# Post-norm transformer block: relative-position attention followed by a GELU feed-forward

A Trainium2 kernel in raw Bass, and a series of changes to it. Each change is traced through the code, then its result is given.

The kernel runs in three parts: projections to queries, keys and values in DRAM scratch, an attention part over groups of `HG` = 2 heads, and the output projection with normalisation and feed-forward. The attention part is a software pipeline of steps, each with `UNITS` = 16 units in 8 pairs. PE makes band products up to three steps ahead, "looks" (scores for the row maximum) `LOOK_AHEAD` units ahead, and the scores of the current step. ACT copies bands and computes exponentials, SP writes band chunks to `band_scr`, the pool queue reads them back skewed into `band` and negates the maxima, and DVE reduces the looks. Semaphores order it all: `s_b[m]` counts band reads, `s_seen` counts, once per head, the looks that DVE has read from the three slots of `ring_ps`, and `s_rm`, `s_mm`, `s_turn` and `s_tc` carry the row maxima from DVE to the pool queue, PE, ACT and SP.

## The inputs

The reference program's inputs, by name, type and shape:

~~~text
L0_attn_q: float32 [8, 1024, 256]
L0_attn_in_proj_weight: float32 [768, 256]
L0_attn_in_proj_bias: float32 [768]
L0_attn_out_w: float32 [256, 256]
L0_attn_out_b: float32 [256]
L0_attn_rel_pe: float32 [129, 16]
L0_ffn_w1: float32 [1024, 256]
L0_ffn_b1: float32 [1024]
L0_ffn_w2: float32 [256, 1024]
L0_ffn_b2: float32 [256]
~~~

## The kernel

This version passes the check below. Parts that the changes do not touch are left out, as marked.

~~~python
from contextlib import ExitStack
import concourse.bass as bass
from concourse import mybir
F32 = mybir.dt.float32
F32R = mybir.dt.float32r
ALU = mybir.AluOpType
ACT = mybir.ActivationFunctionType
AX_X = mybir.AxisListType.X
P = 128
TERM_Q = (0, 0, 1)
TERM_K = (1, 0, 0)
TERMS = len(TERM_Q)
PARTS = 2
def flat(ap, offset, dims):
    return bass.AP(tensor=ap.tensor, offset=ap.offset + offset, ap=[list(d) for d in dims])
def over(ap, count, at):
    dims = [list(d) for d in ap.ap]
    return bass.AP(tensor=ap.tensor, offset=ap.offset, ap=dims[:at] + [[0, count]] + dims[at:])
def post_ln_block(nc, x, w_in, b_in, w_out, b_out, rel, w1, b1, w2, b2, out):
    B, T, E = x.shape
    R, D = rel.shape
    H = E // D
    HID = w1.shape[0]
    REACH = R // 2
    NT = T // P
    HG = 2
    NG = H // HG
    G = B * NG
    KE = E // P
    KH = HID // P
    VC = D + 1
    PAD = 32
    HALF = REACH
    ROWS = TERMS * D
    QROWS = ROWS + 2
    ROW_TILE = P // HG
    SLOTS = 4
    RIGHT = NT - 2
    KCOLS = (RIGHT + NT + 1) * P
    EPS = 1e-5
    assert R == P + 1 and QROWS <= ROW_TILE and KE == 2 and T == 1024
    outer = ExitStack()
    with outer:
        def sem_in(ctx, name):
            return ctx.enter_context(nc.semaphore(name))
        def sb_in(ctx, name, shape, dt):
            return ctx.enter_context(nc.sbuf_tensor(name, shape, dt))
        q_scr = nc.dram_tensor("q_scr", [PARTS, G, HG * D, T], F32).ap()
        k_scr = nc.dram_tensor("k_scr", [PARTS, G, HG * D, KCOLS], F32).ap()
        v_scr = nc.dram_tensor("v_scr", [G, P, NT * HG * VC], F32).ap()
        BAND_ROW = 3 * P
        band_scr = nc.dram_tensor("band_scr", [SLOTS * HG * NT * P + 1, BAND_ROW], F32).ap()
        o_scr = nc.dram_tensor("o_scr", [B, H, 2, PAD, T // 2], F32).ap()
        inverse_scr = nc.dram_tensor("inverse_scr", [B * T // 512, H, 512], F32).ap()
# ... lines 55 to 65 left out
        TOK = 512
        TT = TOK // P
        HM = P // D
        SPREAD = P // H
        EARLY = 2
# ... lines 71 to 86 left out
        def load_queries(eng, i, c):
            for h in range(HG):
                r0 = h * ROW_TILE
                part = [q_scr[p, i * SLOTS + c, h * D:(h + 1) * D] for p in range(PARTS)]
                eng.dma_start(queries[r0:r0 + 2 * D, c % SLOTS].bitcast(F32),
                              over(part[0], 2, 0)).then_inc(s_q[c % SLOTS], 16)
                eng.dma_start(queries[r0 + 2 * D:r0 + 3 * D, c % SLOTS].bitcast(F32),
                              part[1]).then_inc(s_q[c % SLOTS], 16)
        def load_heads(sp, it, raw):
            a, b = it % EARLY, it // EARLY
            weights = o_scr[b, :, a, D, :]
            sp.dma_start(sums[:, a], weights.rearrange("h (c t) -> h c t", c=SPREAD)).then_inc(s_sums[a], 16)
            for m in range(KE):
                sp.dma_start(raw[:, a, m], o_scr[b, m * HM:(m + 1) * HM, a, 0:D, :]).then_inc(s_heads[a], 16)
        def load_residual(sp, it, raw):
            sp.dma_start(raw[:, it % EARLY], x_rows[it * TOK:(it + 1) * TOK, :]
                         .rearrange("(j p) e -> p j e", p=P)).then_inc(s_xin[it % EARLY], 16)
        def spread_inverse(sp, it, wide):
            a = it % EARLY
            sp.wait_ge(s_rec, it + 1)
            sp.dma_start(inverse_scr[it].rearrange("h (c t) -> h c t", c=SPREAD), inverse[:, a]).then_inc(s_invw[a], 16)
            sp.wait_ge(s_invw[a], 16 * (it // EARLY + 1))
            for m in range(KE):
                sp.dma_start(wide[:, a, m], over(inverse_scr[it, m * HM:(m + 1) * HM, :], D, 1)).then_inc(s_inv[a], 16)
        def invert(dve, it):
            a = it % EARLY
            dve.wait_ge(s_sums[a], 16 * (it // EARLY + 1))
            if it >= EARLY:
                dve.wait_ge(s_invw[a], 16 * (it // EARLY))
            nc.vector.reciprocal(inverse[:, a], sums[:, a]).then_inc(s_rec, 1)
        with ExitStack() as ctx:
            def sb(name, shape, dt):
                return sb_in(ctx, name, shape, dt)
            def sem(name):
                return sem_in(ctx, name)
# ... lines 122 to 129 left out
            bank = [ctx.enter_context(nc.psum_tensor(f"bank{i}", [P, 512], F32)) for i in range(8)]
# ... lines 131 to 169 left out
            PRODUCTS = 12
            token = sb("token", [P, 2], F32)
            STORES = 2 * PARTS + PARTS + 1
            s_passed = sem("waits_passed1")
            s_turned = sem("x_turned")
            s_job = sem("product_ready")
# ... lines 176 to 180 left out
            def key_pieces(half):
                if half == 0:
                    return [(0, HALF, RIGHT * P, bk_right), (HALF, 512, RIGHT * P, bk_left), (2 * P, 512, -2 * P, bk_right)]
                return [(0, 512, RIGHT * P + 512, bk_left), (0, 512, 512 - 2 * P, bk_right)]
# ... lines 185 to 199 left out
            FIRST_SIGN, LAST_JOB = 5, len(jobs) - 1
            block = ctx.enter_context(nc.Block())
            @block.sync
            def _(sp):
# ... lines 204 to 224 left out
                with sp.Fori(0, B // 2) as i:
                    for a in range(2):
                        b = i * 2 + a
                        def rows_of(scr, c):
                            return scr[c, bass.ds(b * NG, NG)].rearrange("g r t -> (g r) t").rearrange(
                                "(m p) t -> p m t", p=P)
                        sp.wait_ge(s_lo, b * 8 + 12)
                        sp.sem_inc(s_passed, 1)
                        for c in range(PARTS):
                            sp.dma_start(rows_of(k_scr, c)[:, :, 0:KCOLS - P],
# ... lines 235 to 238 left out
                        sp.wait_ge(s_vev, b * 4 + 8)
                        sp.sem_inc(s_passed, 1)
                        sp.dma_start(v_scr[bass.ds(b * NG, NG)].rearrange("g p c -> p g c"),
                                     v_s[:, a].rearrange("p g n h d -> p g (n h d)")).then_inc(s_store[a], 16)
                        sp.wait_ge(s_lo, b * 8 + 16)
                        sp.sem_inc(s_passed, 1)
                        for c in range(PARTS):
                            sp.dma_start(rows_of(q_scr, c), q_parts[:, a, c].bitcast(F32)).then_inc(s_store[a], 16)
# ... lines 247 to 253 left out
                def evacuate(n):
                    src, dst = jobs[n]
                    act.wait_ge(s_tr, n + 1)
                    nc.scalar.activation(dst, bank[n % 8][:, 0:len(src) * P], ACT.Copy).then_inc(s_eva, 1)
# ... lines 258 to 331 left out
                def evacuate(n):
                    src, dst = jobs[n]
                    dve.wait_ge(s_tr, n + 1)
                    nc.vector.tensor_copy(dst, bank[n % 8][:, 0:len(src) * P]).then_inc(s_evd, 1)
# ... lines 336 to 363 left out
                        def low_part(dst, src, hi, bias):
                            return nc.vector.scalar_tensor_tensor(out=dst, in0=src, scalar=bias, in1=hi.bitcast(F32),
                                                                  op0=ALU.add, op1=ALU.subtract)
# ... lines 367 to 407 left out
                def turn_weights(n):
                    src, dst = jobs[n]
                    for j, a in enumerate(src):
                        last = nc.tensor.transpose(bank[n % 8][:, j * P:(j + 1) * P], a, ident[:])
                    last.then_inc(s_tr, 1)
# ... lines 413 to 462 left out
                            shift = HALF if what == 0 else 0
                            for m in range(2):
                                for half in range(2):
                                    dst = free_bank()
                                    for kt in range(KE):
                                        c0 = shift + half * 512
                                        last = nc.tensor.matmul(dst[:, :],
                                                                wT[:, kt, what * E + m * P:what * E + (m + 1) * P],
                                                                xT[:, a, kt, c0:c0 + 512],
                                                                start=(kt == 0), stop=(kt == KE - 1))
                                    last.then_inc(s_job, 1)
                                    job += 1
                pe.wait_ge(s_w, 16 * 2)
                pe.wait_ge(s_lo, 8 * B + 8)
                for n in range(FIRST_SIGN, len(jobs)):
                    if n == FIRST_SIGN:
                        pe.wait_ge(s_sgn, 1)
                    if n == FIRST_SIGN + 4:
                        pe.wait_ge(s_sgn, 2)
                    if n == LAST_JOB:
                        pe.wait_ge(s_src, 2)
                    if n >= 12:
                        pe.wait_ge(s_evd if n % 2 else s_eva, (n - 8) // 2 + 1)
                    turn_weights(n)
        with ExitStack() as ctx:
            def sb(name, shape, dt):
                return sb_in(ctx, name, shape, dt)
            def sem(name):
                return sem_in(ctx, name)
            QT = 4
            UNITS = 2 * NT
            CH = NT
            NM = NT // 2
            LOOK_AHEAD = 24
            BAND_STEPS = 3
            BANDS_OUT = 4
            NARROW = P + 2
            BY_ACT = 10
            PROBS = 8
            LOWEST = -3.0e38
            RING = 3
            LOOPS = (G - 4) // SLOTS
            FIRST, LAST = 1, 1 + LOOPS * SLOTS
            VCOLS = NT * HG * VC
            LOADS = 2 * HG
            READS = (2, 1, 1, 3)
            assert NT == 2 * QT and LAST <= G - 3
            keys = sb("keys", [P, SLOTS, KCOLS], F32R)
            values = sb("values", [P, SLOTS, VCOLS + P // 4], F32)
            band_all = sb("band_all", [P, 2 * P + SLOTS * NT * HG * 2 * P], F32)
            no_band = band_all[:, 0:2 * P]
            band = band_all[:, 2 * P:].rearrange("p (a m h e c) -> p a m h e c", a=SLOTS, m=NM, h=HG, e=2)
            band_out = carried[:].rearrange("p (a h e c) -> p a h e c", a=BANDS_OUT, h=HG, e=2)
            early_raw = band[:, 0, 0:NM // 2].rearrange("p m h e c -> p (m h e c)").rearrange(
                "p (a m t) -> p a m t", a=EARLY, m=KE)
            early_wide = band[:, 0, NM // 2:NM].rearrange("p m h e c -> p (m h e c)").rearrange(
                "p (a m t) -> p a m t", a=EARLY, m=KE)
            early_x = band[:, 1, 0:NM // 2].rearrange("p m h e c -> p (m h e c)").rearrange(
                "p (a t e) -> p a t e", a=EARLY, t=TT)
            probs = sb("probs", [P, PROBS, HG, 512], F32)
            partial_max = sb("partial_max", [P, 2, HG, QT, 2], F32)
            row_max = sb("row_max", [P, HG, 2, QT], F32)
            negative = sb("negative", [P, HG, 2, QT], F32)
            negative_parts = sb("negative_parts", [P, HG, PARTS, 2, QT], F32)
            zero = sb("zero", [P, HG, 2, QT], F32)
            minus_max = sb("minus_max", [HG * PARTS * NT, P], F32R)
            weighted_s = sb("weighted_s", [P, 2, 512], F32)
            ones = sb("ones", [2, 512], F32)
            token = sb("token2", [P, 2], F32)
            weigh_ps = [ctx.enter_context(nc.psum_tensor(f"weigh_ps{a}", [P, HG, 512], F32)) for a in range(2)]
            ring_ps = ctx.enter_context(nc.psum_tensor("ring_ps", [P, RING, 512], F32))
            sum_ps = ctx.enter_context(nc.psum_tensor("sum_ps", [P, 512], F32))
            s_set = sem("constants_set")
            s_one = sem("ones_in")
            s_k = [sem(f"keys_in{a}") for a in range(SLOTS)]
            s_v = [sem(f"values_in{a}") for a in range(SLOTS)]
            s_bp = sem("band_product_ready")
            s_be = sem("band_product_read")
            s_bf = sem("band_ends_filled")
            s_bw = [sem(f"band_written{a}") for a in range(BANDS_OUT)]
            s_b = [sem(f"band_in{m}") for m in range(NM)]
            s_look = sem("look_ready")
            s_seen = sem("look_read")
            s_rm = sem("row_max_ready")
            s_neg = sem("minus_max_ready")
            s_passed = sem("waits_passed")
            s_mm = sem("minus_max_split")
            s_turn = sem("minus_max_turned")
            s_tc = sem("minus_max_copied")
            s_min = [sem(f"minus_max_in{a}") for a in range(SLOTS)]
            s_sc = sem("scores_ready")
            s_pr = sem("probs_ready")
            s_av = sem("weighted_block_ready")
            s_ws = sem("weighted_sum_copied")
            s_ho = [sem(f"weighted_sum_stored{a}") for a in range(2)]
            def looks_at(step, u):
                return 0 <= step * UNITS + u + LOOK_AHEAD < G * UNITS
            TURN_AT = 10
            def turns_at(step, u):
                return u == TURN_AT and 0 <= step + 1 < G
            def bands_at(step, m):
                return 0 <= band_index(step, m) < G * NT
            def look_index(step, u):
                return step * UNITS + u + LOOK_AHEAD
            def band_index(step, m):
                return (step + BAND_STEPS) * NT + m - QT
            def turn_index(step, u):
                return step + 1
            def weighed(m):
                return (2 * m + 1, 2 * m) if m > QT else (2 * m, 2 * m + 1)
            def position(step, m, part):
                return step * UNITS + 2 * m + part
            START = BAND_STEPS
            slot_of, before = {}, {}
            look_heads = {}
            weigh_of, weigh_before = {}, {}
            LOOK_SLOTS = (((0, 1), (2, 0)), ((1, 2), (0, 2)))
            weighs = 0
            in_slot, in_weigh = [None] * RING, [None] * 2
            def occupy(what, slot):
                slot_of[what], before[what] = slot, in_slot[slot]
                in_slot[slot] = what
            for step in range(-START, G):
                for m in range(NT):
                    for u in (2 * m, 2 * m + 1):
                        if turns_at(step, u):
                            occupy(("turn", turn_index(step, u)), 1)
                        if looks_at(step, u):
                            n = look_index(step, u)
                            look_heads[n] = (1, 0) if u % 2 == 0 and (m % 2 == 0) != turns_at(step, u) else (0, 1)
                            slots = LOOK_SLOTS[m % 2][u % 2]
                            for h in look_heads[n]:
                                occupy(("look", HG * n + h), slots[h])
                    for what, filled in ((("scores", position(step, m, 0)), step >= 0),
# ... lines 597 to 601 left out
                        weighs += 1
            def cnt(i, per_step, value):
                return i * (SLOTS * per_step) + value
            def key_tile(n, tile):
                return RIGHT + n if n <= tile + 1 else n - 2
            block = ctx.enter_context(nc.Block())
            def load_keys(eng, i, c):
                for h in range(HG):
                    r0 = h * ROW_TILE
                    part = [k_scr[p, i * SLOTS + c, h * D:(h + 1) * D] for p in range(PARTS)]
                    eng.dma_start(keys[r0:r0 + D, c % SLOTS].bitcast(F32), part[1]).then_inc(s_k[c % SLOTS], 16)
                    eng.dma_start(keys[r0 + D:r0 + 3 * D, c % SLOTS].bitcast(F32),
                                  over(part[0], 2, 0)).then_inc(s_k[c % SLOTS], 16)
            def load_values(eng, i, c):
                eng.dma_start(values[:, c % SLOTS, 0:VCOLS], v_scr[i * SLOTS + c]).then_inc(s_v[c % SLOTS], 16)
            def band_base(c, m):
                return (c % SLOTS * NM + m) * HG * 2 * P * BAND_ROW + P
            @block.sync
            def _(sp):
                def write_bands(i, n):
                    c, m = n // NM, n % NM
                    if n < BY_ACT:
                        sp.wait_ge(s_be, 2 * n + 2)
                    else:
                        sp.wait_ge(s_bf, cnt(i, NM, n + 1 - BY_ACT))
                    sp.dma_start(flat(band_scr, band_base(c, m), [[BAND_ROW, P], [P * BAND_ROW, HG * 2], [1, 2 * P]]),
                                 band_out[:, n % BANDS_OUT].rearrange("p h e c -> p (h e) c")
                                 ).then_inc(s_bw[n % BANDS_OUT], 16)
                def load_minus_max(i, step):
                    c = step + 1
                    sp.wait_ge(s_tc, cnt(i, 1, c + 1))
                    for h in range(HG):
                        r0 = h * ROW_TILE + ROWS
# ... lines 635 to 638 left out
                def store_sums(i, c):
                    sp.wait_ge(s_ws, cnt(i, 1, c + 1))
                    rows = o_scr.rearrange("b h g r t -> (b h g r) t")
                    sp.dma_start(rows[bass.ds((i * SLOTS + c) * P, P)], weighted_s[:, c % 2]).then_inc(s_ho[c % 2], 16)
                def unit(i, step, u):
                    m = u // 2
                    if turns_at(step, u):
                        load_minus_max(i, step)
                    if u == 5 and step > 0:
                        store_sums(i, step - 1)
                    if u % 4 == 3:
                        chunk = band_index(step, m) // 2
                        if 0 <= chunk < G * NM:
                            write_bands(i, chunk)
                sp.wait_ge(s_set, 5)
                for h in range(HG):
# ... lines 655 to 658 left out
                for step in range(-START, FIRST):
                    for u in range(UNITS):
                        unit(0, step, u)
                with sp.Fori(0, LOOPS) as i:
                    for k in range(SLOTS):
                        for u in range(UNITS):
                            unit(i, FIRST + k, u)
                for step in range(LAST, G):
                    for u in range(UNITS):
                        unit(0, step, u)
                    if step == G - 2:
                        sp.wait_ge(s_sc, 2 * UNITS * (G - 3))
                        for a in range(2):
                            sp.wait_ge(s_ho[a], 16 * (NG // 2 + 1))
                        for it in range(EARLY):
                            load_heads(sp, it, early_raw)
                        for it in range(EARLY):
                            spread_inverse(sp, it, early_wide)
                        sp.wait_ge(s_sc, 2 * UNITS * (G - 2))
                        for it in range(EARLY):
                            load_residual(sp, it, early_x)
# ... lines 680 to 683 left out
            def _(pool):
                def read_bands(i, n):
                    c, m = n // NM, n % NM
                    pool.wait_ge(s_bw[n % BANDS_OUT], cnt(i, 16 * NM // BANDS_OUT, 16 * (n // BANDS_OUT + 1)))
                    pool.sem_inc(s_passed, 1)
                    def read(e, c0, c1, offset):
                        pool.dma_start(band[:, c % SLOTS, m, :, e, c0:c1],
                                     flat(band_scr, band_base(c, m) + e * P * BAND_ROW + offset,
                                          [[BAND_ROW - 1, P], [2 * P * BAND_ROW, HG], [1, c1 - c0]])
                                     ).then_inc(s_b[m], 16)
                    if m == 0:
                        read(0, HALF, 2 * P, HALF)
                        read(1, 0, 2 * P, 0)
                    elif m == NM - 1:
                        read(0, 0, 2 * P, 0)
                        read(1, 0, P, 0)
                        read(1, P, P + HALF, 2 * P)
                    else:
                        pool.dma_start(band[:, c % SLOTS, m].rearrange("p h e c -> p (h e) c"),
                                     flat(band_scr, band_base(c, m), [[BAND_ROW - 1, P], [P * BAND_ROW, HG * 2], [1, 2 * P]])
                                     ).then_inc(s_b[m], 16)
                def minus_maxima(i, step):
                    c = step + 1
                    pool.wait_ge(s_rm, cnt(i, 2, 2 * c + 2))
                    nc.gpsimd.tensor_tensor(negative[:], zero[:], row_max[:], ALU.subtract)
                    nc.gpsimd.tensor_tensor(negative_parts[:, :, 0].bitcast(F32R), zero[:], row_max[:],
                                            ALU.subtract).then_inc(s_neg, 1)
                    pool.wait_ge(s_neg, cnt(i, 1, c + 1))
                    nc.gpsimd.tensor_tensor(negative_parts[:, :, 1], negative[:], negative_parts[:, :, 0],
                                            ALU.subtract).then_inc(s_mm, 1)
                def fill_ends(i, step, quarter):
                    n = (step + BAND_STEPS) * NM + quarter - 2
                    if BY_ACT <= n < G * NM:
                        pool.wait_ge(s_be, cnt(i, NT, 2 * n + 2))
                        pool.sem_inc(s_passed, 1)
                        tiles = 1 if n % NM == NM - 1 else 2
                        out = band_out[:, n % BANDS_OUT, :, 0:tiles]
                        last = None
                        for e in range(tiles):
                            end = out[:, :, e, P]
                            last = nc.gpsimd.tensor_copy(out[:, :, e, NARROW:2 * P],
                                                         flat(end, 0, [end.ap[0], end.ap[1], [0, P - 2]]))
                        last.then_inc(s_bf, 1)
                def read_chunk(i, step, quarter):
                    chunk = (step + BAND_STEPS) * NM + quarter - 3
                    if 0 <= chunk < G * NM:
                        read_bands(i, chunk)
                def step_of(i, step):
                    if 0 <= step and step + 3 < G:
                        if step > 0:
                            pool.wait_ge(s_sc, cnt(i, 2 * UNITS, step * 2 * UNITS))
                        load_queries(pool, i, step + 3)
                    read_chunk(i, step, 0)
                    fill_ends(i, step, 0)
                    if 0 <= step and step + 3 < G:
                        if step > 0:
                            pool.wait_ge(s_av, cnt(i, NT, step * NT))
                        load_keys(pool, i, step + 3)
                        load_values(pool, i, step + 3)
                    fill_ends(i, step, 1)
                    if 0 <= step + 1 < G:
                        minus_maxima(i, step)
                    read_chunk(i, step, 1)
                    if step == -2:
                        load_queries(pool, 0, 2)
                    fill_ends(i, step, 2)
                    read_chunk(i, step, 2)
                    if step == -2:
                        load_keys(pool, 0, 1)
                        load_values(pool, 0, 0)
                    fill_ends(i, step, 3)
                    read_chunk(i, step, 3)
                    if step == -1:
                        load_keys(pool, 0, 2)
                        load_values(pool, 0, 1)
                        load_values(pool, 0, 2)
                for a in range(2):
                    nc.gpsimd.memset(token[:, a:a + 1], 0.0).then_inc(s_ho[a], 16)
                load_keys(pool, 0, 0)
                nc.gpsimd.memset(no_band, 0.0).then_inc(s_set, 1)
                nc.gpsimd.memset(ones[:], 1.0).then_inc(s_set, 1)
                nc.gpsimd.memset(zero[:], 0.0).then_inc(s_set, 1)
                nc.gpsimd.memset(band[:, :, 0, :, 0, 0:HALF], 0.0).then_inc(s_set, 1)
                nc.gpsimd.memset(band[:, :, NM - 1, :, 1, P + HALF:2 * P], 0.0).then_inc(s_set, 1)
                nc.gpsimd.memset(values[:, :, VCOLS:], 0.0).then_inc(s_set, 1)
                pool.wait_ge(s_set, 6)
                for step in range(-START, FIRST):
                    step_of(0, step)
                with pool.Fori(0, LOOPS) as i:
                    for k in range(SLOTS):
                        step_of(i, FIRST + k)
                for step in range(LAST, G):
                    step_of(0, step)
                for it in range(EARLY):
                    pool.wait_ge(s_heads[it], 16 * KE)
                    pool.wait_ge(s_inv[it], 16 * KE)
                    nc.gpsimd.tensor_tensor(heads[:, it], early_raw[:, it], early_wide[:, it], ALU.mult).then_inc(s_hn, 1)
                for it in range(EARLY):
                    pool.wait_ge(s_xin[it], 16)
                    nc.gpsimd.tensor_tensor(x_bo[:, it], early_x[:, it], over(bo_row[:], TT, 1), ALU.add).then_inc(s_xb, 1)
            @block.scalar
            def _(act):
                def copy_sums(i, c):
                    act.wait_ge(s_av, cnt(i, NT, (c + 1) * NT))
                    act.wait_ge(s_ho[c % 2], cnt(i, 8, 16 * (c // 2 + 1)))
                    nc.scalar.activation(weighted_s[:, c % 2], sum_ps[:], ACT.Copy).then_inc(s_ws, 1)
                def copy_band(i, n):
                    chunk, e = n // 2, n % 2
                    act.wait_ge(s_bp, cnt(i, NT, n + 1))
                    if e == 0 and chunk >= BANDS_OUT:
                        act.wait_ge(s_bw[chunk % BANDS_OUT], cnt(i, 16 * NM // BANDS_OUT, 16 * (chunk // BANDS_OUT)))
                    product, kept = weigh_ps[weigh_of["band", n]], band_out[:, chunk % BANDS_OUT, :, e]
                    width = 2 * P if n % NT == NT - 1 else NARROW
                    if chunk < BY_ACT and width == NARROW:
                        end = product[:, :, P]
                        nc.scalar.activation(kept[:, :, NARROW:2 * P], flat(end, 0, [end.ap[0], end.ap[1], [0, P - 2]]),
                                             ACT.Copy)
                    nc.scalar.activation(kept[:, :, 0:width], product[:, :, 0:width], ACT.Copy).then_inc(s_be, 1)
                def copy_turned(i, n):
                    act.wait_ge(s_turn, cnt(i, 1, n + 1))
                    nc.scalar.activation(minus_max[:], ring_ps[0:HG * PARTS * NT, slot_of["turn", n], 0:P],
                                         ACT.Copy).then_inc(s_tc, 1)
                def expo(i, step, m, part):
                    at = position(step, m, part)
                    u = weighed(m)[part]
                    act.wait_ge(s_sc, cnt(i, 2 * UNITS, 2 * (at + 1)))
                    nc.scalar.activation(probs[:, u % PROBS], weigh_ps[weigh_of["scores", at]][:],
                                         ACT.Exp).then_inc(s_pr, 1)
                def pair(i, step, m):
                    if turns_at(step, 2 * m):
                        copy_turned(i, turn_index(step, 2 * m))
                    if step >= 0:
                        expo(i, step, m, 0)
                    if m == 1 and step > 0:
                        copy_sums(i, step - 1)
                    if bands_at(step, m):
# ... lines 820 to 834 left out
            def _(dve):
                def look(i, n):
                    c, li = n // UNITS, n % UNITS
                    tile, half = li // 2, li % 2
                    g, e = tile // QT, tile % QT
                    if half == 0:
                        reads = 16 * READS[tile // 2]
                        if tile % 2 == 0:
                            dve.wait_ge(s_b[tile // 2], cnt(i, reads, (c + 1) * reads))
                            dve.sem_inc(s_passed, 1)
                        dve.wait_ge(s_look, cnt(i, HG * UNITS, HG * (n + 1)))
                        first, second = slot_of["look", HG * n], slot_of["look", HG * n + 1]
                        nc.vector.reduce_max(partial_max[:, g, :, e, 0], ring_ps[:, first:second + 1],
                                             AX_X).then_inc(s_seen, HG)
                        if li % NT == 0 and n > 0:
                            row_maxima(i, n)
                        return
                    for h in range(HG):
                        dve.wait_ge(s_look, cnt(i, HG * UNITS, HG * n + h + 1))
                        dve.sem_inc(s_passed, 1)
                        mine = band[:, c % SLOTS, tile // 2, h, tile % 2]
                        bias = flat(no_band, 0, [mine.ap[0], [mine.offset - no_band.offset, 2], [1, 2 * P]])
                        both = ring_ps[:, slot_of["look", HG * n + h]].rearrange("p (a c) -> p a c", a=2)
                        nc.vector.tensor_tensor_reduce(out=both, in0=both, in1=bias, scale=1.0, scalar=LOWEST,
                                                       op0=ALU.add, op1=ALU.max, accum_out=partial_max[:, g, h, e, 1:2]
                                                       ).then_inc(s_seen, 1)
                def row_maxima(i, n):
                    g = (n // NT - 1) % 2
                    dve.wait_ge(s_seen, cnt(i, HG * UNITS, HG * n))
                    nc.vector.tensor_reduce(row_max[:, :, g], partial_max[:, g], AX_X, ALU.max).then_inc(s_rm, 1)
                def unit(i, step, u):
                    if looks_at(step, u):
                        look(i, look_index(step, u))
                    if look_index(step, u) == G * UNITS:
                        row_maxima(i, G * UNITS)
                dve.wait_ge(s_set, 5)
                for step in range(-START, G):
                    for u in range(UNITS):
                        unit(0, step, u)
                for it in range(EARLY):
                    invert(dve, it)
            @block.tensor
            def _(pe):
                def query_rows(c, h, rows, c0, c1):
                    return queries[h * ROW_TILE:h * ROW_TILE + rows, c % SLOTS, c0:c1]
                def key_rows(c, h, rows, c0, c1):
                    return keys[h * ROW_TILE:h * ROW_TILE + rows, c % SLOTS, c0:c1]
                def wait_for(i, reader):
                    if reader:
                        kind, n = reader
                        if kind == "look":
                            pe.wait_ge(s_seen, cnt(i, HG * UNITS, seen_count(n)))
                        elif kind == "turn":
                            pe.wait_ge(s_tc, cnt(i, 1, n + 1))
                        elif kind == "scores":
                            pe.wait_ge(s_pr, cnt(i, UNITS, n + 1))
                        else:
                            pe.wait_ge(s_be, cnt(i, NT, n + 1))
                def seen_count(n):
                    return n // HG * HG + HG if n // HG % 2 == 0 else n + 1
                def ring_bank(i, what):
                    wait_for(i, before[what])
                    return ring_ps[:, slot_of[what]]
# ... lines 898 to 912 left out
                def look(i, n, h):
                    c, li = n // UNITS, n % UNITS
                    tile, half = li // 2, li % 2
                    if li == 0 and h == look_heads[n][0]:
                        pe.wait_ge(s_k[c % SLOTS], i * (16 * LOADS) + 16 * LOADS * (c // SLOTS + 1))
                    dst = ring_bank(i, ("look", HG * n + h))
# ... lines 919 to 922 left out
                def turn_max(i, n):
                    pe.wait_ge(s_mm, cnt(i, 1, n + 1))
                    dst = ring_bank(i, ("turn", n))
                    nc.tensor.transpose(dst[0:HG * PARTS * NT, 0:P],
                                        negative_parts[:].rearrange("p h c g t -> p (h c g t)"),
                                        ident[:]).then_inc(s_turn, 1)
# ... lines 929 to 962 left out
                def weighted(i, c, n):
                    pe.wait_ge(s_pr, cnt(i, UNITS, c * UNITS + 2 * n + 2))
                    if n == 0:
                        pe.wait_ge(s_v[c % SLOTS], i * 16 + 16 * (c // SLOTS + 1))
                        if c > 0:
                            pe.wait_ge(s_ws, cnt(i, 1, c))
                    for h in range(HG):
                        for g in range(2):
# ... lines 971 to 975 left out
                def lagging(i, step, m):
                    if m >= 2 and step >= 0:
                        weighted(i, step, m - 2)
                    elif step > 0:
                        weighted(i, step - 1, NT - 2 + m)
# ... lines 981 to 1018 left out
        with ExitStack() as ctx:
            def sb(name, shape, dt):
                return sb_in(ctx, name, shape, dt)
            def sem(name):
                return sem_in(ctx, name)
            IT = B * T // TOK
            HALVES = 2
            SKIPS = 4
            assert KH == 2 * TT and T == 2 * TOK and IT >= 4 and TT == 2 * HALVES
            inverse_wide = sb("inverse_wide", [P, 2, KE, TOK], F32)
            heads_raw = sb("heads_raw", [P, 2, KE, TOK], F32)
# ... lines 1030 to 1049 left out
            att_ps = ctx.enter_context(nc.psum_tensor("att_ps", [P, TT, E], F32))
            turn_ps = ctx.enter_context(nc.psum_tensor("turn_ps", [P, KE, TOK], F32))
            hid_ps = [ctx.enter_context(nc.psum_tensor(f"hid_ps{a}", [P, TOK], F32)) for a in range(2)]
            out_ps = ctx.enter_context(nc.psum_tensor("out_ps", [P, TT, E], F32))
# ... lines 1054 to 1081 left out
            def _(sp):
                for it in range(EARLY, IT):
                    sp.wait_ge(s_rec, it - 1)
                    sp.wait_ge(s_xb, it - 1)
                    sp.wait_ge(s_hn, it - 1)
                    load_heads(sp, it, heads_raw)
                    load_residual(sp, it, x_in)
                    spread_inverse(sp, it, inverse_wide)
            @block.gpsimd
            def _(pool):
                def divide(it):
                    a = it % 2
                    pool.wait_ge(s_heads[a], 32 * (it // 2 + 1))
                    pool.wait_ge(s_inv[a], 32 * (it // 2 + 1))
                    if it >= 2:
                        pool.wait_ge(s_att, it - 1)
                    nc.gpsimd.tensor_tensor(heads[:, a], heads_raw[:, a], inverse_wide[:, a],
                                            ALU.mult).then_inc(s_hn, 1)
                def residual(it):
                    a = it % 2
                    pool.wait_ge(s_xin[a], 16 * (it // 2 + 1))
                    if it >= 2:
                        pool.wait_ge(s_y, it - 1)
                    nc.gpsimd.tensor_tensor(x_bo[:, a], x_in[:, a], over(bo_row[:], TT, 1), ALU.add).then_inc(s_xb, 1)
                def skip(it):
                    pool.wait_ge(s_x1, it + 1)
                    if it >= SKIPS:
                        pool.wait_ge(s_z, it - SKIPS + 1)
                    nc.gpsimd.tensor_tensor(x1_b2[:, it % SKIPS], x1[:, it % 2], over(b2_row[:], TT, 1),
                                            ALU.add).then_inc(s_x1b, 1)
                def add_skip(it):
                    pool.wait_ge(s_zp, HALVES * (it + 1))
                    pool.wait_ge(s_x1b, it + 1)
                    nc.gpsimd.tensor_tensor(z[:, it % 2], z[:, it % 2], x1_b2[:, it % SKIPS], ALU.add).then_inc(s_z, 1)
# ... lines 1116 to 1154 left out
            def _(dve):
                def scale(it, half):
                    dve.wait_ge(s_ff, HALVES * it + half + 1)
                    if it >= 2 and half == 0:
                        dve.wait_ge(s_fin, it - 1)
                    t = slice(half * HALVES, (half + 1) * HALVES)
                    nc.vector.tensor_tensor(z[:, it % 2, t], out_ps[:, t], over(alpha2_row[:], TT // HALVES, 1),
                                            ALU.mult).then_inc(s_zp, 1)
                def low_part(it, j):
                    count = it * KH + (j + 1)
                    dve.wait_ge(s_g, count)
                    if j == 0 and it >= 2:
                        dve.wait_ge(s_ff, HALVES * (it - 1))
                    nc.vector.tensor_tensor(hidden[:, it % 2, 1, j], gelu[:, j % 2], hidden[:, it % 2, 0, j].bitcast(F32),
                                            ALU.subtract).then_inc(s_lo, 1)
                def split_x1T(it):
                    dve.wait_ge(s_xh, it + 1)
                    nc.vector.tensor_tensor(x1T[:, it % 2, 1], turn_ps[:], x1T[:, it % 2, 0].bitcast(F32),
                                            ALU.subtract).then_inc(s_x1T, 1)
                def add_residual(it):
                    dve.wait_ge(s_att, it + 1)
                    dve.wait_ge(s_xb, it + 1)
                    if it >= 1:
                        dve.wait_ge(s_x1, it)
                    nc.vector.tensor_tensor(y[:], att_ps[:], x_bo[:, it % 2], ALU.add).then_inc(s_y, 1)
# ... lines 1180 to 1206 left out
                def z_shift_of(it):
                    dve.wait_ge(s_zd, it + 1)
                    if it >= 1:
                        dve.wait_ge(s_fin, it)
                    nc.vector.scalar_tensor_tensor(out=z_shift[:], in0=z_mv[:, :, 0], scalar=-1.0, in1=z_rstd[:],
                                                   op0=ALU.mult, op1=ALU.mult).then_inc(s_shift, 1)
# ... lines 1213 to 1249 left out
            def _(act):
                def gelus(it, js):
                    for j in js:
                        count = it * KH + (j + 1)
                        act.wait_ge(s_h, count)
                        if count > 2:
                            act.wait_ge(s_lo, count - 2)
                        if j == 0 and it >= 2:
                            act.wait_ge(s_ff, HALVES * (it - 1))
                        nc.scalar.activation(gelu[:, j % 2], hid_ps[j % 2][:], ACT.Gelu, bias=b1_col[:, j:j + 1],
# ... lines 1260 to 1262 left out
                def copy_turned(it):
                    act.wait_ge(s_turn, it + 1)
                    nc.scalar.activation(x1T[:, it % 2, 0], turn_ps[:], ACT.Copy).then_inc(s_xh, 1)
# ... lines 1266 to 1274 left out
                def store(it):
                    a = it % 2
                    act.wait_ge(s_fin, it + 1)
                    act.dma_start(out_rows[it * TOK:(it + 1) * TOK, :].rearrange("(j p) e -> p j e", p=P),
                                  fin[:, a]).then_inc(s_out[a], 16)
# ... lines 1280 to 1294 left out
            def _(pe):
# ... lines 1296 to 1326 left out
                def layer2(it, t, c):
                    if c == 0:
                        if t == 0:
                            pe.wait_ge(s_g, (it + 1) * KH)
                        if t % HALVES == 0 and it >= 1:
                            pe.wait_ge(s_zp, HALVES * (it - 1) + t // HALVES + 1)
                    elif t == 0:
# ... lines 1334 to 1352 left out
_INS = ['L0_attn_q', 'L0_attn_in_proj_weight', 'L0_attn_in_proj_bias', 'L0_attn_out_w', 'L0_attn_out_b',
        'L0_attn_rel_pe', 'L0_ffn_w1', 'L0_ffn_b1', 'L0_ffn_w2', 'L0_ffn_b2']
_OUTS = [((8, 1024, 256), 'float32')]
def kernel(**inputs):
# ... lines 1357 to 1362 left out
    for name in _INS:
        a = _np.ascontiguousarray(inputs[name])
        arrays[f"in_{name}_dram"] = a
        args.append(nc.dram_tensor(f"in_{name}_dram", a.shape, _mybir.dt.from_np(a.dtype), kind="ExternalInput").ap())
    for i, (shape, dtype) in enumerate(_OUTS):
        dt = _mybir.dt.from_np(_np.dtype(dtype))
        args.append(nc.dram_tensor(f"out_{i}_dram", shape, dt, kind="ExternalOutput").ap())
# ... lines 1370 to 1374 left out
~~~

## The check

Each version is built for the chip and then run in the instruction-level simulator with its race detector on. The run must end, and the outputs must be finite and agree with the reference within bounds. A version can fail by a data race (a PSUM bank conflict among them), a semaphore race, a deadlock, NaN or inf, wrong values, a read of memory that it has not written, or a refusal by the build. The simulator fills memory that was never written with NaN and refuses most reads of bytes that still belong to an earlier tile.

## Change 1, to the kernel above

~~~diff
--- before.py
+++ after.py
@@ -493,7 +493,7 @@
             UNITS = 2 * NT
             CH = NT
             NM = NT // 2
-            LOOK_AHEAD = 24
+            LOOK_AHEAD = 22
             BAND_STEPS = 3
             BANDS_OUT = 4
             NARROW = P + 2
@@ -557,7 +557,7 @@
             s_ho = [sem(f"weighted_sum_stored{a}") for a in range(2)]
             def looks_at(step, u):
                 return 0 <= step * UNITS + u + LOOK_AHEAD < G * UNITS
-            TURN_AT = 10
+            TURN_AT = 12
             def turns_at(step, u):
                 return u == TURN_AT and 0 <= step + 1 < G
             def bands_at(step, m):
@@ -726,6 +726,9 @@
                         last.then_inc(s_bf, 1)
                 def read_chunk(i, step, quarter):
                     chunk = (step + BAND_STEPS) * NM + quarter - 3
+                    if chunk >= NM and (step <= 0 or quarter == 0) and chunk < G * NM:
+                        pool.wait_ge(s_seen, cnt(i, HG * UNITS, HG * (4 * (chunk - NM) + 1)))
+                        pool.sem_inc(s_passed, 1)
                     if 0 <= chunk < G * NM:
                         read_bands(i, chunk)
                 def step_of(i, step):
@@ -741,17 +744,19 @@
                         load_keys(pool, i, step + 3)
                         load_values(pool, i, step + 3)
                     fill_ends(i, step, 1)
-                    if 0 <= step + 1 < G:
-                        minus_maxima(i, step)
                     read_chunk(i, step, 1)
                     if step == -2:
                         load_queries(pool, 0, 2)
                     fill_ends(i, step, 2)
+                    if 0 <= step + 1 < G:
+                        minus_maxima(i, step)
                     read_chunk(i, step, 2)
                     if step == -2:
                         load_keys(pool, 0, 1)
                         load_values(pool, 0, 0)
                     fill_ends(i, step, 3)
+                    if step == -2:
+                        pool.wait_ge(s_seen, HG)
                     read_chunk(i, step, 3)
                     if step == -1:
                         load_keys(pool, 0, 2)
~~~

The change lowers `LOOK_AHEAD` to 22, moves `TURN_AT` to 12, calls `minus_maxima` after `fill_ends` of quarter 2, and adds `s_seen` waits in the pool queue. Two things are to be checked: whether every `read_bands` adds to `s_b[m]` only after the `look` of that chunk's predecessor has passed its wait, and whether `turn_max` gets `s_mm` without a cycle through `fill_ends`.

Look 4k waits on `s_b` for chunk k, and its `reduce_max` brings `s_seen` to 2(4k+1). `read_chunk` asks for that count of chunk - 4 in every step up to 0, and at quarter 0 later; `cnt` adds 128 per trip, four steps of 16 looks. In step s ≥ 1, quarter 1 reads chunk 4s+10, whose predecessor's look is 16s+24, at unit 2. Look 16s+25 puts its second head into slot 2 behind it, so PE waits in pair 1 for `s_seen` at 2(16s+25). `fill_ends` of quarter 1 waits for band 8s+23, of pair 3. Quarters 2 and 3 stand behind `minus_maxima`, whose `s_rm` count 2s+4 is added inside look 16s+32. Each read is therefore ordered after its predecessor's look.

`minus_maxima` of step s needs look 16s+32, now at unit 10. That look needs chunk 4s+8 and its keys, both issued in step s-1. The `s_seen` waits ahead of `minus_maxima` name look 16s+24, at unit 2, or looks of step s-1, whose chunks and turn the pool queue has already served. `fill_ends` of quarter 2, where it acts, needs band 8s+25, of pair 5. The turn at unit 12 lies in pair 6, behind both, so `s_mm` arrives without a circle.

Verdict: it passes the check.

Result: the version passed the check.

## Change 2, on top of change 1

~~~diff
--- before.py
+++ after.py
@@ -755,8 +755,6 @@
                         load_keys(pool, 0, 1)
                         load_values(pool, 0, 0)
                     fill_ends(i, step, 3)
-                    if step == -2:
-                        pool.wait_ge(s_seen, HG)
                     read_chunk(i, step, 3)
                     if step == -1:
                         load_keys(pool, 0, 2)
~~~

The change removes the pool queue's `s_seen` wait that stands before the quarter 3 `read_chunk` at step -2. Two things are to be checked: whether the wait inside `read_chunk` asks at least `HG` of `s_seen` for chunk 4, and whether the read of chunk 4 adds to `s_b[0]` only after the first `look` has passed its wait.

At step -2 and quarter 3, `chunk` is (-2 + 3) * 4 + 3 - 3 = 4. The condition `chunk >= NM and (step <= 0 or quarter == 0) and chunk < G * NM` is true, and with i = 0 the target is `HG * (4 * (chunk - NM) + 1)` = 2. The removed line asked for `HG`, also 2, directly ahead on the same queue. The remaining wait asks for the same count.

`read_bands(0, 4)` comes after that wait and issues two reads, which take `s_b[0]` from 32 to 64. On DVE, `look(0, 0)` first waits for `s_b[0]` at 16 * `READS[0]` = 32, and only its later `reduce_max` adds `HG` to `s_seen`. It is the first look, so a count of 2 exists only once that wait has passed. The read of chunk 4 is ordered after it.

Look 0 falls at unit 10 of step -2, where `turns_at` is false. Its chunk 0 was read at step -3, quarter 3, and `load_keys(pool, 0, 0)` stands ahead of the loops. The held queue owes it nothing.

Verdict: it passes the check.

Result: the version passed the check.

## Change 3, to the kernel above

~~~diff
--- before.py
+++ after.py
@@ -726,6 +726,8 @@
                         last.then_inc(s_bf, 1)
                 def read_chunk(i, step, quarter):
                     chunk = (step + BAND_STEPS) * NM + quarter - 3
+                    if step < 0 and chunk // NM == 1:
+                        pool.wait_ge(s_seen, HG * (4 * (chunk % NM) + 1))
                     if 0 <= chunk < G * NM:
                         read_bands(i, chunk)
                 def step_of(i, step):
~~~

The change makes `read_chunk` wait on `s_seen` before chunks 4 to 7 are read in the steps below 0. Two things are to be checked: whether the looks that bring `s_seen` to each count can run while the pool queue stands at that wait, and whether `HG * (4 * (chunk % NM) + 1)` names the `look` that waits on `s_b` for the chunk `NM` earlier.

The condition selects chunk 4 at step -2, quarter 3, and chunks 5, 6 and 7 at step -1, quarters 0 to 2; the targets are 2, 10, 18 and 26. With `LOOK_AHEAD` 24, looks 0 and 4 fall at units 8 and 12 of step -2, where `turns_at` is false. They need chunk 0, read at step -3, chunk 1, read at step -2, quarter 0, and the keys loaded ahead of the loops. Chunks 6 and 7 stand behind `minus_maxima` of step -1, which waits for `s_rm` at 2. The second `row_maxima` has itself waited for `s_seen` at 32, so 18 and 26 are already met. That call needs look 16, at unit 8 of step -1, ahead of the turn at unit 10; chunk 4 and `load_keys(pool, 0, 1)` were issued earlier. No wait closes a circle.

Looks 0, 4, 8 and 12 are those that wait on `s_b[0]` to `s_b[3]` for chunks 0 to 3. Every look adds 2, so `s_seen` stands at 8j before look 4j, and its `reduce_max` makes it 8j+2, which is `HG * (4 * j + 1)`. Chunk 4+j has `chunk % NM` = j, the same semaphore.

Verdict: it passes the check.

Result: the version passed the check.

## Change 4, to the kernel above

~~~diff
--- before.py
+++ after.py
@@ -726,6 +726,8 @@
                         last.then_inc(s_bf, 1)
                 def read_chunk(i, step, quarter):
                     chunk = (step + BAND_STEPS) * NM + quarter - 3
+                    if step <= 0 and chunk >= NM:
+                        pool.wait_ge(s_seen, HG * (4 * (chunk - NM) + 1))
                     if 0 <= chunk < G * NM:
                         read_bands(i, chunk)
                 def step_of(i, step):
~~~

The change makes `read_chunk` wait on `s_seen` before every chunk from `NM` on that is read in steps up to 0. Two things are to be checked: whether each count is reached by looks that need nothing the pool queue issues after the wait, and whether `HG * (4 * (chunk - NM) + 1)` matches what `look` has added to `s_seen` by then.

The waits in steps up to 0 cover chunks 4 to 12, so the targets run 2, 10, 18 and so on to 66, and chunk k names look 4(k-4). Chunk 4 names look 0, at unit 8 of step -2; chunk 5 names look 4, at unit 12. Neither has a turn ahead of it, and chunks 0 and 1 are already read. Chunk 9, at step 0, quarter 0, names look 20, at unit 12 of step -1. It follows the turn at unit 10, whose `minus_maxima` stands earlier in the pool queue, and it needs chunk 5, also issued earlier.

Chunks 6 to 8 and 10 to 12 come behind `minus_maxima` of their own step s. That call waits for `s_rm` at 2s+4, added by `row_maxima(i, n)` with n = 16s+32, which has waited for `s_seen` at 2n. Quarters 1 and 2 find their counts met. Quarter 3 asks for 2n+2, added by the `reduce_max` issued just ahead of that `row_maxima`.

A half 0 look adds `HG` at once and a half 1 look adds 1 twice. Look 4j, the one that waits on `s_b`, thus ends at `HG * (4 * j + 1)`, the count used.

Verdict: it passes the check.

Result: the version passed the check.

## Change 5, to the kernel above

~~~diff
--- before.py
+++ after.py
@@ -726,6 +726,9 @@
                         last.then_inc(s_bf, 1)
                 def read_chunk(i, step, quarter):
                     chunk = (step + BAND_STEPS) * NM + quarter - 3
+                    if chunk >= NM and (step <= 0 or quarter == 0) and chunk < G * NM:
+                        pool.wait_ge(s_seen, cnt(i, HG * UNITS, HG * (4 * (chunk - NM) + 1)))
+                        pool.sem_inc(s_passed, 1)
                     if 0 <= chunk < G * NM:
                         read_bands(i, chunk)
                 def step_of(i, step):
~~~

The change adds an `s_seen` wait and an `s_passed` increment to `read_chunk` from chunk `NM` on, for all quarters up to step 0 and for quarter 0 afterwards. Two things are to be checked: whether the `cnt` target equals the true `s_seen` count in the `Fori` loop and in the steps outside it, and whether the awaited looks can finish while the pool queue is held.

Every look adds 2 to `s_seen`, so look 4j, which waits on `s_b` for chunk j, brings it to `HG * (4 * j + 1)`. Inside `Fori` the step is 1 + k and trip i stands for 4i steps: the true chunk is 16i higher, the look 64i higher and the count 128i higher. `cnt(i, HG * UNITS, ...)` adds i * 4 * 32 = 128i. The steps up to 0 and those from `LAST` call `step_of(0, step)` with the true step. The target is exact in all three places.

Quarter 0 of step s reads chunk 4s+9 and awaits look 16s+20, at unit 12 of step s-1. The turn at unit 10 ahead of it needs `minus_maxima` of step s-1, and the look needs chunk 4s+5; the pool queue issued both a step earlier.

Chunk 4 awaits look 0, at unit 8 of step -2, where no turn exists. In steps -1 and 0, quarters 1 to 3 stand behind `minus_maxima`, whose `s_rm` count comes from the `row_maxima` queued behind the `reduce_max` of look 16s+32. The largest count, 2(16s+33), is that instruction's own.

Verdict: it passes the check.

Result: the version passed the check.

## Change 6, on top of change 2

~~~diff
--- before.py
+++ after.py
@@ -493,7 +493,7 @@
             UNITS = 2 * NT
             CH = NT
             NM = NT // 2
-            LOOK_AHEAD = 22
+            LOOK_AHEAD = 24
             BAND_STEPS = 3
             BANDS_OUT = 4
             NARROW = P + 2
~~~

The change sets `LOOK_AHEAD` back to 24, while `TURN_AT` stays 12 and `minus_maxima` and the `s_seen` waits stay where they are. Two things are to be checked: whether `row_max` and `negative_parts` are consumed before the earlier looks lead to their next overwrite, and whether each `read_bands` still follows the `look` that waits on `s_b[m]` for the preceding chunk.

`minus_maxima` of step s reads `row_max` once `s_rm` is 2s+4 and ends by adding to `s_mm`. The next `row_maxima` runs in look 16s+40, which with `LOOK_AHEAD` 24 falls at unit 0 of step s+1. PE issues that look behind the turn at unit 12 of step s, which waits for `s_mm` at s+2, so the overwrite of `row_max` follows its reads. `negative_parts` is rewritten after look 16s+48, at unit 8 of step s+1. The Trainium skill's TensorE page says matmuls complete in program order, so the transpose has read it by then. The turn is reachable: look 16s+32 lies at unit 8, band 8s+25, for the fill ahead of `minus_maxima`, lies in pair 5, and the `s_seen` waits ahead of it name look 16s+24, at unit 0, or looks of step s-1.

Steps up to 0, and quarter 0 later, wait for `s_seen` at the count of look 4(chunk - 4). In step s ≥ 1, quarter 1 reads chunk 4s+10 and needs look 16s+24, at unit 0. Unit 1's second head reuses slot 0, so PE waits there for 2(16s+25). Band 8s+21, needed for the chunk, comes in pair 1. Quarters 2 and 3 stand behind `minus_maxima`, hence behind look 16s+32.

Verdict: it passes the check.

Result: the version passed the check.
